# Last-tile hand-off between the state-space phase and the feed-forward phase: new home for the final x2 tile, direct gathering of last-token rows, earlier first z load, Pool reorder

A Trainium2 kernel in raw Bass, reviewed for correctness before it was run.

## The reference

~~~python
import numpy as np
import jax
import jax.numpy as jnp
def _softmax(x, axis=-1):
    return jax.nn.softmax(x, axis=axis)
def _gelu(x):
    return jax.nn.gelu(x, approximate=True)
def _silu(x):
    return jax.nn.silu(x)
def _sigmoid(x):
    return jax.nn.sigmoid(x)
def _layernorm(x, axis=-1, eps=1e-05):
    m = jnp.mean(x, axis=axis, keepdims=True)
    v = jnp.var(x, axis=axis, keepdims=True)
    return (x - m) / jnp.sqrt(v + eps)
def _scatter_add(tgt, idx, src, axis=0):
    return tgt.at[idx].add(src)
def _segment_sum(src, seg, n):
    return jax.ops.segment_sum(src, seg, n)
kernel_name = 'mk_perceiver_d1_seqx_r2_0635d6'
def setup_inputs(seed: int=0):
    np.random.seed(seed)
    _w = jnp.asarray
    def _rec_inputs():
        import jax
        import jax.numpy as jnp
        _rk = jax.random.key(seed)
        x = 7.22e-05 + 1 * jax.random.normal(jax.random.fold_in(_rk, 1), (32, 32, 1024), jnp.float32)
        _lenS = 32 - jax.random.randint(jax.random.fold_in(_rk, 7), (32,), 0, max(1, 32 // 4) + 1, jnp.int32)
        _lenS2 = 257 - jax.random.randint(jax.random.fold_in(_rk, 8), (32,), 0, max(1, 257 // 4) + 1, jnp.int32)
        _ctx_512P = jax.random.normal(jax.random.fold_in(_rk, 11), (32, 16, 256), jnp.float32)
        _ctx_512c = jax.random.dirichlet(jax.random.fold_in(_rk, 511), 0.3 * jnp.ones((16,), jnp.float32), (32, 257))
        _ctx_512t = jnp.einsum('bsk,bkd->bsd', _ctx_512c, _ctx_512P)
        _ctx_512t = _ctx_512t * jax.lax.rsqrt(jnp.mean(jnp.square(_ctx_512t)) + 1e-12) * 0.953939
        ctx_512 = -0.000514642 + 1.00011 * (_ctx_512t + 0.3 * jax.random.normal(jax.random.fold_in(_rk, 611), (32, 257, 256), jnp.float32))
        return (x, ctx_512)
    x, ctx_512 = _rec_inputs()
    def _L0_xattn_setup():
        import jax, jax.numpy as jnp
        import numpy as np
        B, S, H, NH, L = (2, 1024, 1024, 16, 256)
        HD = H // NH
        key = jax.random.key(seed)
        k1, k2, k3, k4, k5 = jax.random.split(key, 5)
        scale = 0.02
        return {'q': jax.random.normal(k1, (B, S, H), dtype=jnp.float32), 'latent_kv': jax.random.normal(k2, (B, S, L), dtype=jnp.float32), 'Wq': jax.random.normal(k3, (H, H), dtype=jnp.float32) * scale, 'Wkv_expand': jax.random.normal(k4, (2 * H, L), dtype=jnp.float32) * scale, 'Wout': jax.random.normal(k5, (H, H), dtype=jnp.float32) * scale}
    _L0_xattn_all = _L0_xattn_setup()
    _L0_xattn_in = {k: v for k, v in _L0_xattn_all.items() if k in ('Wq', 'Wkv_expand', 'Wout')}
    del _L0_xattn_all
    def _L0_attn_setup():
        import jax, jax.numpy as jnp
        import numpy as np
        import math
        D_MODEL = 1024
        D_STATE = 128
        R_MIN = 0.0
        R_MAX = 0.9
        MAX_PHASE = 6.283185307179586
        B_SZ = 4
        T_LEN = 1024
        key = jax.random.key(seed)
        k_x, k_bre, k_bim, k_cre, k_cim = jax.random.split(key, 5)
        x = jax.random.normal(k_x, (B_SZ, T_LEN, D_MODEL), dtype=jnp.float32)
        u = np.linspace(0.0, 1.0, D_STATE, dtype=np.float64)
        mag_init = np.clip(R_MIN + (R_MAX - R_MIN) * u, 1e-06, 1.0 - 1e-06)
        nu_init = -np.log(mag_init)
        nu_log = jnp.asarray(np.log(np.clip(np.expm1(nu_init), 1e-06, None)), dtype=jnp.float32)
        theta_log = jnp.asarray(np.linspace(math.log(0.0001), math.log(MAX_PHASE), D_STATE), dtype=jnp.float32)
        B_re = jax.random.normal(k_bre, (D_STATE, D_MODEL), dtype=jnp.float32) / math.sqrt(D_MODEL)
        B_im = jax.random.normal(k_bim, (D_STATE, D_MODEL), dtype=jnp.float32) / math.sqrt(D_MODEL)
        C_re = jax.random.normal(k_cre, (D_MODEL, D_STATE), dtype=jnp.float32) / math.sqrt(D_STATE)
        C_im = jax.random.normal(k_cim, (D_MODEL, D_STATE), dtype=jnp.float32) / math.sqrt(D_STATE)
        D = jnp.ones((D_MODEL,), dtype=jnp.float32)
        return {'x': x, 'nu_log': nu_log, 'theta_log': theta_log, 'B_re': B_re, 'B_im': B_im, 'C_re': C_re, 'C_im': C_im, 'D': D}
    _L0_attn_all = _L0_attn_setup()
    _L0_attn_in = {k: v for k, v in _L0_attn_all.items() if k in ('nu_log', 'theta_log', 'B_re', 'B_im', 'C_re', 'C_im', 'D')}
    del _L0_attn_all
    def _L0_ffn_setup():
        import jax, jax.numpy as jnp
        import numpy as np
        EPS = 1e-06
        K_STEPS = 4
        USE_GATING = True
        def layer_norm(x, gamma, beta):
            mu = jnp.mean(x, axis=-1, keepdims=True)
            var = jnp.mean(jnp.square(x - mu), axis=-1, keepdims=True)
            return (x - mu) * jax.lax.rsqrt(var + EPS) * gamma + beta
        key = jax.random.key(seed)
        B, L, D, H = (4, 2048, 1024, 4096)
        ks = jax.random.split(key, 16)
        s = 0.02
        return {'x': jax.random.normal(ks[0], (B, L, D), dtype=jnp.float32), 'in_gamma': jnp.ones((D,), jnp.float32), 'in_beta': jnp.zeros((D,), jnp.float32), 'agg_w': jax.random.normal(ks[1], (D, D), jnp.float32) * s, 'agg_b': jnp.zeros((D,), jnp.float32), 'pn_gamma': jnp.ones((D,), jnp.float32), 'pn_beta': jnp.zeros((D,), jnp.float32), 'd1_w': jax.random.normal(ks[2], (D, H), jnp.float32) * s, 'd1_b': jnp.zeros((H,), jnp.float32), 'd2_w': jax.random.normal(ks[3], (H, D), jnp.float32) * s, 'd2_b': jnp.zeros((D,), jnp.float32), 'bc_w': jax.random.normal(ks[4], (D, D), jnp.float32) * s, 'bc_b': jnp.zeros((D,), jnp.float32), 'gate_w': jax.random.normal(ks[5], (D, D), jnp.float32) * s, 'gate_b': jnp.zeros((D,), jnp.float32), 'out_gamma': jnp.ones((D,), jnp.float32), 'out_beta': jnp.zeros((D,), jnp.float32)}
    _L0_ffn_all = _L0_ffn_setup()
    _L0_ffn_in = {k: v for k, v in _L0_ffn_all.items() if k in ('in_gamma', 'in_beta', 'agg_w', 'agg_b', 'pn_gamma', 'pn_beta', 'd1_w', 'd1_b', 'd2_w', 'd2_b', 'bc_w', 'bc_b', 'gate_w', 'gate_b', 'out_gamma', 'out_beta')}
    del _L0_ffn_all
    return {'x': x, 'ctx_512': ctx_512, 'L0_xattn_Wq': _L0_xattn_in['Wq'], 'L0_xattn_Wkv_expand': _L0_xattn_in['Wkv_expand'], 'L0_xattn_Wout': _L0_xattn_in['Wout'], 'L0_attn_nu_log': _L0_attn_in['nu_log'], 'L0_attn_theta_log': _L0_attn_in['theta_log'], 'L0_attn_B_re': _L0_attn_in['B_re'], 'L0_attn_B_im': _L0_attn_in['B_im'], 'L0_attn_C_re': _L0_attn_in['C_re'], 'L0_attn_C_im': _L0_attn_in['C_im'], 'L0_attn_D': _L0_attn_in['D'], 'L0_ffn_in_gamma': _L0_ffn_in['in_gamma'], 'L0_ffn_in_beta': _L0_ffn_in['in_beta'], 'L0_ffn_agg_w': _L0_ffn_in['agg_w'], 'L0_ffn_agg_b': _L0_ffn_in['agg_b'], 'L0_ffn_pn_gamma': _L0_ffn_in['pn_gamma'], 'L0_ffn_pn_beta': _L0_ffn_in['pn_beta'], 'L0_ffn_d1_w': _L0_ffn_in['d1_w'], 'L0_ffn_d1_b': _L0_ffn_in['d1_b'], 'L0_ffn_d2_w': _L0_ffn_in['d2_w'], 'L0_ffn_d2_b': _L0_ffn_in['d2_b'], 'L0_ffn_bc_w': _L0_ffn_in['bc_w'], 'L0_ffn_bc_b': _L0_ffn_in['bc_b'], 'L0_ffn_gate_w': _L0_ffn_in['gate_w'], 'L0_ffn_gate_b': _L0_ffn_in['gate_b'], 'L0_ffn_out_gamma': _L0_ffn_in['out_gamma'], 'L0_ffn_out_beta': _L0_ffn_in['out_beta']}
def reference(x, ctx_512, L0_xattn_Wq, L0_xattn_Wkv_expand, L0_xattn_Wout, L0_attn_nu_log, L0_attn_theta_log, L0_attn_B_re, L0_attn_B_im, L0_attn_C_re, L0_attn_C_im, L0_attn_D, L0_ffn_in_gamma, L0_ffn_in_beta, L0_ffn_agg_w, L0_ffn_agg_b, L0_ffn_pn_gamma, L0_ffn_pn_beta, L0_ffn_d1_w, L0_ffn_d1_b, L0_ffn_d2_w, L0_ffn_d2_b, L0_ffn_bc_w, L0_ffn_bc_b, L0_ffn_gate_w, L0_ffn_gate_b, L0_ffn_out_gamma, L0_ffn_out_beta):
    import jax
    import jax.numpy as jnp
    def _L0_xattn_ref(q, latent_kv, Wq, Wkv_expand, Wout):
        import jax, jax.numpy as jnp
        import numpy as np
        B, S, H, NH, L = (2, 1024, 1024, 16, 256)
        HD = H // NH
        b, sq, _ = q.shape
        sk = latent_kv.shape[1]
        qp = q @ Wq.T
        kv = latent_kv @ Wkv_expand.T
        k, v = jnp.split(kv, 2, axis=-1)
        qh = qp.reshape(b, sq, NH, HD).transpose(0, 2, 1, 3)
        kh = k.reshape(b, sk, NH, HD).transpose(0, 2, 1, 3)
        vh = v.reshape(b, sk, NH, HD).transpose(0, 2, 1, 3)
        inv_sqrt_d = 1.0 / jnp.sqrt(jnp.float32(HD))
        scores = jnp.einsum('bhqd,bhkd->bhqk', qh, kh) * inv_sqrt_d
        causal = jnp.tril(jnp.ones((sq, sk), dtype=bool))
        scores = jnp.where(causal, scores, jnp.finfo(scores.dtype).min)
        attn = jax.nn.softmax(scores, axis=-1)
        out = jnp.einsum('bhqk,bhkd->bhqd', attn, vh)
        out = out.transpose(0, 2, 1, 3).reshape(b, sq, H)
        return out @ Wout.T
    def _L0_attn_ref(x, nu_log, theta_log, B_re, B_im, C_re, C_im, D):
        import jax, jax.numpy as jnp
        import numpy as np
        import math
        D_MODEL = 1024
        D_STATE = 128
        R_MIN = 0.0
        R_MAX = 0.9
        MAX_PHASE = 6.283185307179586
        B_SZ = 4
        T_LEN = 1024
        nu = jax.nn.softplus(nu_log)
        mag = jnp.exp(-jnp.exp(nu))
        theta = jnp.exp(theta_log)
        A_re = mag * jnp.cos(theta)
        A_im = mag * jnp.sin(theta)
        gamma = jnp.sqrt(jnp.clip(1.0 - mag * mag, 0.0))
        gB_re = gamma[:, None] * B_re
        gB_im = gamma[:, None] * B_im
        Bu_re = jnp.einsum('btd,nd->btn', x, gB_re)
        Bu_im = jnp.einsum('btd,nd->btn', x, gB_im)
        def step(h, bu):
            h_re, h_im = h
            bu_re, bu_im = bu
            new_re = A_re * h_re - A_im * h_im + bu_re
            new_im = A_re * h_im + A_im * h_re + bu_im
            return ((new_re, new_im), (new_re, new_im))
        Bsz = x.shape[0]
        h0 = jnp.zeros((Bsz, A_re.shape[0]), dtype=x.dtype)
        _, (H_re, H_im) = jax.lax.scan(step, (h0, h0), (jnp.swapaxes(Bu_re, 0, 1), jnp.swapaxes(Bu_im, 0, 1)))
        H_re = jnp.swapaxes(H_re, 0, 1)
        H_im = jnp.swapaxes(H_im, 0, 1)
        y = jnp.einsum('btn,dn->btd', H_re, C_re) - jnp.einsum('btn,dn->btd', H_im, C_im) + D * x
        return y
    def _L0_ffn_ref(x, in_gamma, in_beta, agg_w, agg_b, pn_gamma, pn_beta, d1_w, d1_b, d2_w, d2_b, bc_w, bc_b, gate_w, gate_b, out_gamma, out_beta):
        import jax, jax.numpy as jnp
        import numpy as np
        EPS = 1e-06
        K_STEPS = 4
        USE_GATING = True
        def layer_norm(x, gamma, beta):
            mu = jnp.mean(x, axis=-1, keepdims=True)
            var = jnp.mean(jnp.square(x - mu), axis=-1, keepdims=True)
            return (x - mu) * jax.lax.rsqrt(var + EPS) * gamma + beta
        x_norm = layer_norm(x, in_gamma, in_beta)
        thought = x_norm[:, -1, :] @ agg_w + agg_b
        for _ in range(K_STEPS):
            t = layer_norm(thought, pn_gamma, pn_beta)
            t = jax.nn.gelu(t @ d1_w + d1_b, approximate=False)
            thought = thought + (t @ d2_w + d2_b)
        broadcast = (thought @ bc_w + bc_b)[:, None, :]
        if USE_GATING:
            gate = jax.nn.sigmoid(x @ gate_w + gate_b)
            out = x + gate * broadcast
        else:
            out = x + broadcast
        return layer_norm(out, out_gamma, out_beta)
    x = x + _L0_xattn_ref(_layernorm(x, axis=-1), ctx_512, L0_xattn_Wq, L0_xattn_Wkv_expand, L0_xattn_Wout)
    x = x + _L0_attn_ref(_layernorm(x, axis=-1), L0_attn_nu_log, L0_attn_theta_log, L0_attn_B_re, L0_attn_B_im, L0_attn_C_re, L0_attn_C_im, L0_attn_D)
    x = x + _L0_ffn_ref(_layernorm(x, axis=-1), L0_ffn_in_gamma, L0_ffn_in_beta, L0_ffn_agg_w, L0_ffn_agg_b, L0_ffn_pn_gamma, L0_ffn_pn_beta, L0_ffn_d1_w, L0_ffn_d1_b, L0_ffn_d2_w, L0_ffn_d2_b, L0_ffn_bc_w, L0_ffn_bc_b, L0_ffn_gate_w, L0_ffn_gate_b, L0_ffn_out_gamma, L0_ffn_out_beta)
    return x
_drawn_inputs = setup_inputs
def setup_inputs(seed=0):
    import zlib
    import numpy as np
    out = dict(_drawn_inputs(seed))
    spreads = {'L0_attn_D': (1.0, 0.2),
     'L0_ffn_in_gamma': (1.0, 0.545),
     'L0_ffn_in_beta': (0.0, 0.555),
     'L0_ffn_agg_b': (0.0, 0.351),
     'L0_ffn_pn_gamma': (1.0, 0.2),
     'L0_ffn_pn_beta': (0.0, 0.433),
     'L0_ffn_d1_b': (0.0, 0.283),
     'L0_ffn_d2_b': (0.0, 0.1),
     'L0_ffn_bc_b': (0.0, 0.639),
     'L0_ffn_gate_b': (0.0, 0.8),
     'L0_ffn_out_gamma': (1.0, 0.2),
     'L0_ffn_out_beta': (0.0, 0.282)}
    factors = {'L0_xattn_Wq': 5.387}
    for name, (base, spread) in spreads.items():
        noise = np.random.default_rng([zlib.crc32(name.encode()), seed]).standard_normal(out[name].shape)
        drawn = base * np.exp(spread * noise) if base else spread * noise
        out[name] = jnp.asarray(drawn.astype(out[name].dtype))
    for name, factor in factors.items():
        out[name] = (out[name] * factor).astype(out[name].dtype)
    return out
~~~

## The kernel before

This version passed the check below.

Parts that the change does not touch are left out, as marked.

~~~python
from contextlib import ExitStack
import concourse.bass as bass
from concourse import mybir
F32 = mybir.dt.float32
I32 = mybir.dt.int32
ALU = mybir.AluOpType
ACT = mybir.ActivationFunctionType
AX = mybir.AxisListType
P = 128
BANK = 512
TWO_PI = 6.283185307179586
MASKED = -1.0e38
LN_EPS = 1e-5
FFN_EPS = 1e-6
class Count:
    def __init__(self, sem):
        self.sem, self.n, self.term = sem, 0, 0
    def one(self, instruction, by=1):
        instruction.then_inc(self.sem, by)
        self.n += by
        return self.term + self.n
    def enter(self, turn, per_turn):
# ... lines 23 to 26 left out
def build(nc, x, ctx_512, Wq, Wkv, Wout, nu_log, theta_log, B_re, B_im, C_re, C_im, Dskip,
          in_gamma, in_beta, agg_w, agg_b, pn_gamma, pn_beta, d1_w, d1_b, d2_w, d2_b,
          bc_w, bc_b, gate_w, gate_b, out_gamma, out_beta, out):
    NB, SQ, D = x.shape
    L = ctx_512.shape[2]
    HEADS = 16
    HD = D // HEADS
    KD, KL = D // P, L // P
    BT = P // SQ
    G = NB // BT
    NST = nu_log.shape[0]
    HID = d1_w.shape[1]
    NJ = 4
    W4 = D // NJ
    H4 = HID // NJ
    STEPS = 4
    assert SQ == 32 and P == NST and L == 2 * P and W4 == 256 and H4 == 2 * BANK
    x_t = x.rearrange("b s d -> (b s) d").rearrange("(g p) d -> g p d", p=P)
    out_t = out.rearrange("b s d -> (b s) d").rearrange("(g p) d -> g p d", p=P)
    wo_t = Wout.rearrange("(g p) d -> g p d", p=P)
    with ExitStack() as ctx:
        mem = ctx.enter_context(nc.sbuf_tensor("mem", [P, 53200], F32))
        ps = ctx.enter_context(nc.psum_tensor("ps", [P, 8 * BANK], F32))
# ... lines 50 to 58 left out
        R_WQ = 0
        R_WKV = KD * D
        R_O = R_WKV + KL * 2 * D
        R_WO = R_O + G * D
        R_BC = R_WO + KD * D
        R_T = R_BC + 4 * D
# ... lines 65 to 68 left out
        bT = shaped(take(2 * D, R_BC), c=2, k=KD, n=NST)
        cT = shaped(take(2 * D, R_BC + 2 * D), c=2, n=D)
        gw = shaped(take(KD * D, R_WO), k=KD, n=D)
        raw = [take(D, R_T + i * D) for i in range(4)]
        qT = shaped(take(D, R_T + 4 * D), c=KD, t=P)
        kT = shaped(take(D, R_T + 5 * D), c=KD, t=P)
        v = take(D, R_T + 6 * D)
        ctx_in = take(L, R_T + 7 * D)
        ctxT = shaped(take(L, R_T + 7 * D + L), k=KL, t=P)
        raw_bc = take(4 * P, R_T + 7 * D + 2 * L)
        top[0] = R_T + 8 * D
        R_U = top[0]
        x_in = take(D)
        xn = take(D)
        xnT = shaped(take(D), k=KD, t=P)
        raw_wo = take(D)
        scores = shaped(take(HEADS * SQ), h=HEADS, k=SQ)
        probs = take(HEADS * SQ)
        probsT = shaped(take(HEADS * P), h=HEADS, q=P)
        o_st = take(D, R_T)
        oT = shaped(take(D, R_T + D), k=KD, t=P)
        xd = take(D, R_U + D)
        x2 = take(D, R_U + 2 * D)
        xd_last = take(D, R_U + 3 * D)
        x2_last = x_in
        x1 = take(D, R_U + 4 * D)
        x1n = take(D, R_U + 5 * D)
        x1nT = shaped(take(D, R_U + 6 * D), k=KD, t=P)
        top[0] = R_U + 7 * D
        R_STATE = top[0]
        state = [shaped(take(2 * BT * 48), c=2, b=BT, t=48) for _ in range(2)]
        stmp = shaped(take(2 * P), c=2, b=BT, t=SQ)
        R_H = top[0]
        hT = shaped(take(2 * P), c=2, b=BT, t=SQ)
        R_SKIP = top[0]
        dskip = take(D)
        zst = take(D, R_U)
        zT = shaped(take(D, R_U + D), k=KD, t=P)
        hid = take(H4, R_T)
        hidT = shaped(take(H4, R_T + D), c=H4 // P, m=P)
        th = take(W4, R_U + 4 * D)
        thb = take(W4, R_U + 4 * D + W4)
        tn = take(W4, R_U + 4 * D + 2 * W4)
        bcast = shaped(take(D, R_U + 5 * D), j=NJ, n=W4)
        gate_out = take(D, R_U + 5 * D)
        gate_bias = take(D, R_U + 6 * D)
        d1_bias = take(H4, R_SKIP)
        spread = shaped(take(G * P, R_STATE), g=G, t=P)
        tT = shaped(take(2 * P, R_H), c=2, m=P)
# ... lines 118 to 122 left out
        packed_names = ["in_g", "in_b", "agg_b", "pn_g", "pn_b", "d2_b", "bc_b"]
        packed = {n: take(W4) for n in packed_names}
        ident = take(P)
        same_row = take(P)
        causal = take(SQ)
        group_mask = take(NJ)
        small = take(176)
        mvz = shaped(take(2 * G), g=G, c=2)
        zscale = take(G)
        zshift = take(G)
        SLOT = 2 * D
# ... lines 134 to 136 left out
        RING, RES = len(ring), len(resident)
        EARLY = 5
        D1P = 2 * KD
        D2P = HID // P // 2
        PIECES = D1P + D2P
        assert (PIECES - RES) % RING == 0
        s6 = shaped(small[:, 0:12], a=2, c=6)
        mv = small[:, 12:14]
        veps = small[:, 14:15]
        rstd = small[:, 15:16]
        power = small[:, 16:17]
        mx = small[:, 17:33]
        rs = small[:, 33:49]
# ... lines 150 to 155 left out
        s6f = small[:, 101:107]
        s24 = shaped(small[:, 107:131], j=NJ, c=6)
        ssmk = small[:, 131:133]
        powers8 = small[:, 133:141]
# ... lines 160 to 164 left out
        x2_d = nc.dram_tensor("x2_spill", [G, P, D], F32, kind="Internal").ap()
        gate_d = nc.dram_tensor("gate_spill", [G, P, D], F32, kind="Internal").ap()
        def bank(i, cols=BANK):
            return ps[:, i * BANK:i * BANK + cols]
        TA, TB = bank(0), bank(1)
        def sem(name):
            return ctx.enter_context(nc.semaphore(name))
# ... lines 172 to 187 left out
        b_full, b_free = sem("b_full"), sem("b_free")
        var_ready = sem("var_ready")
        rstd_ready = sem("rstd_ready")
        xn_ready = sem("xn_ready")
        qk_full, qk_evac = sem("qk_full"), sem("qk_evac")
# ... lines 193 to 198 left out
        ost_ready = sem("ost_ready")
        y_full, y_read = sem("y_full"), sem("y_read")
        x1_ready = sem("x1_ready")
        x1n_ready = sem("x1n_ready")
        xd_ready = sem("xd_ready")
        bu_full, bu_evac = sem("bu_full"), sem("bu_evac")
        h_ready = sem("h_ready")
        c_full, c_read = sem("c_full"), sem("c_read")
        par_loaded = sem("par_loaded")
        gbias_loaded = sem("gbias_loaded")
# ... lines 209 to 211 left out
        res_in = sem("res_in")
        zv_ready, zr_ready = sem("zv_ready"), sem("zr_ready")
        st_in, st_full = sem("st_in"), sem("st_full")
        tn_ready = sem("tn_ready")
# ... lines 216 to 220 left out
        sig_ready = sem("sig_ready")
        x2_stored = sem("x2_stored")
        res_late = sem("res_late")
        th_loaded, zx_loaded = sem("th_loaded"), sem("zx_loaded")
        gate_stored = sem("gate_stored")
        back_in = [sem(f"back_in{i}") for i in range(2)]
# ... lines 227 to 239 left out
        PER_TILE = 3
        NB1 = NB0 + PER_TILE * G
        N_RING = PIECES - RES
        RESIDENT_Q = [1, 4, 7, 10, 12, 15, 18, 20, 22, 24, 28, 31]
        BC_DONE = 2 * (KD // 2) + STEPS * N_RING
        NB2 = NB1 + 2 * G
        AGG = KD // 2
        chunk_of = [(j, c) for j in range(NJ) for c in range(2)]
        def piece_source(q):
            if q < D1P:
                i, k = divmod(q, KD)
                return d1_w[k * P:(k + 1) * P, :].rearrange("p (j n) -> p j n", j=NJ)[:, :, i * BANK:(i + 1) * BANK]
            c, jp = divmod(q - D1P, 2)
            return d2_w.rearrange("(j c p) n -> p c j n", j=NJ, c=H4 // P)[:, c, 2 * jp:2 * jp + 2, :]
        def as_piece(slot, q):
            return shaped(slot, j=NJ, n=BANK) if q < D1P else shaped(slot, j=2, n=D)
        @block.sync
        def _(sp):
            def load_ctx(g):
                for j in range(BT):
                    sp.dma_start(ctx_in[32 * j:32 * j + SQ, :], ctx_512[g * BT + j, 0:SQ, :])\
                      .then_inc(ctx_loaded, 16)
            def load_prep(g):
# ... lines 263 to 265 left out
                for n, w in enumerate((B_re, B_im)):
                    sp.dma_start(raw_bc[:, (2 + n) * P:(3 + n) * P], w[:, bass.ts(g, P)])\
                      .then_inc(bc_loaded, 16)
            sp.dma_start(x_in, x_t[0, :, :]).then_inc(x_loaded, 16)
            for n in range(KD + 4):
                s = n % 4
# ... lines 272 to 283 left out
            sp.wait_ge(xn_ready, 1)
            sp.dma_start(x_in, x_t[1, :, :]).then_inc(x_loaded, 16)
            sp.dma_start(dskip, Dskip[None, :].broadcast_to([P, D])).then_inc(dskip_loaded, 16)
            def next_tile(it):
# ... lines 288 to 292 left out
            with sp.Fori(0, G - 2) as it:
                next_tile(it)
                sp.dma_start(x_in, x_t[it + 2, :, :]).then_inc(x_loaded, 16)
            next_tile(G - 2)
            sp.dma_start(x_in, x_t[0, :, :]).then_inc(x_loaded, 16)
            for name, w in (("in_g", in_gamma), ("in_b", in_beta), ("agg_b", agg_b), ("pn_g", pn_gamma),
                            ("pn_b", pn_beta), ("d2_b", d2_b), ("bc_b", bc_b)):
                for j in range(NJ):
                    sp.dma_start(packed[name][32 * j:32 * j + 32, :],
                                 w[None, j * W4:(j + 1) * W4].broadcast_to([32, W4])).then_inc(par_loaded, 16)
            bc_v = bc_w.rearrange("(n j p) d -> n p j d", j=2, p=P)
            def store_x2(g, x2=x2):
                sp.wait_ge(c_read, 2 * g + 3)
                sp.dma_start(x2_d[g, :, :], x2).then_inc(x2_stored, 16)
            def next_x(g):
                sp.wait_ge(y_read, 2 * g)
                sp.dma_start(x_in, x_t[g, :, :]).then_inc(x_loaded, 16)
            def load_resident(r):
                sp.dma_start(as_piece(resident[r], RESIDENT_Q[r]), piece_source(RESIDENT_Q[r])).then_inc(res_late, 16)
            next_x(1)
            d2_v = d2_w.rearrange("(j c p) n -> p c j n", j=NJ, c=H4 // P)
            with sp.Fori(1, G // 2) as i:
                next_x(2 * i)
                store_x2(2 * i - 2)
                next_x(2 * i + 1)
                store_x2(2 * i - 1)
                sp.wait_ge(ost_ready, 2 * i)
                sp.dma_start(shaped(mem[:, bass.ds(i * SLOT + (R_O - SLOT), SLOT)], j=2, n=D),
                             d2_v[:, bass.ds(i, 1), 0:2, :].rearrange("p c j n -> p (c j) n")).then_inc(res_late, 16)
            sp.wait_ge(ost_ready, G)
            load_resident(EARLY + 4)
            sp.wait_ge(y_full, 2 * G)
            sp.dma_start(gw, gate_w.rearrange("(k p) n -> p k n", p=P)).then_inc(gw_loaded, 16)
            store_x2(G - 2)
            last = x2_d.rearrange("g (b s) d -> (g b) s d", s=SQ)
            old = NB - BT
            sp.wait_ge(xd_ready, G)
            sp.wait_ge(x2_stored, 16 * (G - 1))
            for j in range(NJ):
                sp.dma_start(th[32 * j:32 * j + old, :], last[0:old, SQ - 1, j * W4:(j + 1) * W4])\
                  .then_inc(th_loaded, 16)
            sp.wait_ge(c_read, 2 * G + 1)
            for j in range(NJ):
                sp.dma_start(th[32 * j + old:32 * j + 32, :], x2_last[SQ - 1::SQ, j * W4:(j + 1) * W4])\
                  .then_inc(th_loaded, 16)
            store_x2(G - 1, x2_last)
            sp.wait_ge(c_full, 2 * G)
            load_resident(RES - 2)
            load_resident(RES - 1)
            sp.dma_start(gate_bias, gate_b[None, :].broadcast_to([P, D])).then_inc(gbias_loaded, 16)
            for j in range(NJ):
                sp.dma_start(d1_bias[32 * j:32 * j + 32, :],
                             d1_b[None, j * H4:(j + 1) * H4].broadcast_to([32, H4])).then_inc(gbias_loaded, 16)
            sp.wait_ge(zv_ready, 1)
            load_resident(EARLY)
            with sp.Fori(0, STEPS) as step:
                m = 0
                for q in range(PIECES):
                    if q in RESIDENT_Q:
                        continue
                    s = (AGG + m) % RING
                    sp.wait_ge(slot_used, N_RING * step + AGG + m - RING + 1)
                    sp.dma_start(as_piece(ring[s], q), piece_source(q)).then_inc(slot_in[s], 16)
                    m += 1
            for n in range(AGG):
                m = AGG + STEPS * N_RING + n
                sp.wait_ge(slot_used, m - RING + 1)
                sp.dma_start(shaped(ring[m % RING], j=2, n=D), bc_v[n, :, :, :]).then_inc(slot_in[m % RING], 16)
            sp.wait_ge(g_read, 2 * G + 2)
            sp.dma_start(t_gamma, out_gamma[None, :].broadcast_to([P, D])).then_inc(tail_in, 16)
            sp.dma_start(t_beta, out_beta[None, :].broadcast_to([P, D])).then_inc(tail_in, 16)
            sp.wait_ge(gate_stored, 16 * (G + 1))
            sp.wait_ge(p_full, STEPS)
            for t in range(G):
                if t == 5:
                    sp.wait_ge(slot_used, BC_DONE)
                if t >= 2:
                    sp.wait_ge(back_in[t % 2], 32 * (t // 2))
                sp.dma_start(x_back[:, t, :], x2_d[t, :, :]).then_inc(back_in[t % 2], 16)
# ... lines 372 to 377 left out
        def _(pool):
            chain = Count(pool_chain)
            def then(instruction):
                pool.wait_ge(pool_chain, chain.one(instruction))
            def ones_where_zero(ap, base, pattern):
                return nc.gpsimd.affine_select(out=ap, in_=ap, compare_op=ALU.not_equal, fill=1.0, base=base,
                                               pattern=pattern, channel_multiplier=1)
            then(nc.gpsimd.memset(ident, 0.0))
            then(ones_where_zero(ident, 0, [[-1, P]]))
            then(nc.gpsimd.memset(power, -0.5))
            then(nc.gpsimd.memset(powers8, -0.5))
            then(nc.gpsimd.memset(half, 0.5))
            quad = shaped(probsT[:, 0, :], j=BT, k=SQ)
            then(nc.gpsimd.memset(quad, 0.0))
            then(nc.gpsimd.affine_select(out=quad, in_=quad, compare_op=ALU.is_ge, fill=MASKED, base=0,
                                         pattern=[[-SQ, BT], [-1, SQ]], channel_multiplier=1))
            for j in range(BT):
                then(nc.gpsimd.tensor_copy(causal[32 * j:32 * j + 32, :], quad[32 * j:32 * j + 32, j, :]))
            then(nc.gpsimd.memset(probsT, 0.0))
            for u in state:
                then(nc.gpsimd.memset(u, 0.0))
            nc.gpsimd.memset(group_mask, 0.0).then_inc(const_ready, 1)
            def power_of(dst, src, exponent):
                return nc.gpsimd.tensor_tensor(dst, src, exponent, ALU.pow)
            pool.wait_ge(var_ready, 1)
            power_of(rstd, veps, power).then_inc(rstd_ready, 1)
            pool.wait_ge(const_ready, 1)
            for j in range(NJ):
                then(nc.gpsimd.memset(group_mask[32 * j:32 * j + 32, j:j + 1], 1.0))
            then(nc.gpsimd.memset(same_row, 0.0))
            for m in range(1 - NJ, NJ - 1):
                then(ones_where_zero(same_row, 32 * m, [[-1, P]]))
            ones_where_zero(same_row, 32 * (NJ - 1), [[-1, P]]).then_inc(const_ready, 1)
            pool.wait_ge(ssm_pool, 1)
            power_of(gam, ssm[:, 12:13], half).then_inc(gam_ready, 1)
            with pool.Fori(1, G) as g:
                pool.wait_ge(var_ready, g + 1)
                power_of(rstd, veps, power).then_inc(rstd_ready, 1)
            def load_o(g):
                nc.gpsimd.tensor_copy(o_st, o_all[:, g, :]).then_inc(ost_ready, 1)
            def residual(g, xd=xd):
                pool.wait_ge(var_ready, G + g + 1)
                power_of(rstd, veps, power).then_inc(rstd_ready, 1)
                if xd is not xd_last:
                    pool.wait_ge(c_read, 2 * g + 1)
                pool.wait_ge(x1n_ready, g + 1)
                nc.gpsimd.tensor_tensor(xd, x1n, dskip, ALU.mult).then_inc(xd_half, 1)
                pool.wait_ge(xd_half, g + 1)
                nc.gpsimd.tensor_tensor(xd, xd, x1, ALU.add).then_inc(xd_ready, 1)
            pool.wait_ge(dskip_loaded, 16)
            pool.wait_ge(o_evac, 2)
            load_o(0)
            pool.wait_ge(b_full, NB1 + 1)
            load_o(1)
            residual(0)
            with pool.Fori(1, G - 1) as g:
                pool.wait_ge(b_full, NB1 + 2 * g)
                pool.wait_ge(o_evac, 2 * G)
                load_o(g + 1)
                residual(g)
            residual(G - 1, xd_last)
            pool.wait_ge(zv_ready, 1)
            power_of(zscale, vz, powers8).then_inc(zr_ready, 1)
            pool.wait_ge(c_full, 2 * G)
            then(nc.gpsimd.memset(spread, 0.0))
            for j in range(NJ):
                then(ones_where_zero(spread.rearrange("p g (q s) -> p g q s", q=BT), -32 * j,
                                     [[-BT, G], [-1, BT], [0, SQ]]))
            pool.wait_ge(var_ready, 2 * G + 1)
            power_of(rstd, veps, power).then_inc(rstd_ready, 1)
            pool.wait_ge(var_ready, 2 * G + 2)
            power_of(rstd, veps, power).then_inc(rstd_ready, 1)
            with pool.Fori(0, STEPS) as step:
                pool.wait_ge(var_ready, step + (2 * G + 3))
                power_of(rstd, veps, power).then_inc(rstd_ready, 1)
            pool.wait_ge(gate_stored, 16 * (G + 1))
            nc.gpsimd.memset(bcast, 0.0).then_inc(bzero, 1)
            def skipped(t):
                pool.wait_ge(tz_ready, t + 1)
                nc.gpsimd.tensor_tensor(x_back[:, t, :], x_back[:, t, :], t_beta, ALU.add).then_inc(skip_ready, 1)
            pool.wait_ge(tail_in, 32)
            for t in range(G):
                if t + 1 < G:
                    pool.wait_ge(bb_read, 2 * t + 4)
                    pool.wait_ge(tz_ready, t + 2)
                    nc.gpsimd.tensor_tensor(gate_back[:, t + 1, :], gate_back[:, t + 1, :], t_z[t + 1], ALU.add)\
                        .then_inc(z_added, 1)
                skipped(t)
                pool.wait_ge(var_ready, t + (2 * G + STEPS + 3))
                power_of(t_rstd[t % 2], t_rstd[t % 2], power).then_inc(rstd_ready, 1)
        @block.scalar
        def _(act):
            A = Count(a_free)
            qk, vv = Count(qk_evac), Count(v_evac)
            def copy(dst, src):
                return nc.scalar.activation(dst, src, ACT.Copy)
# ... lines 474 to 535 left out
            def bu(g):
                act.wait_ge(bu_full, g + 1)
                for c in range(2):
                    last = nc.scalar.activation(state[0][:, c, :, 16:16 + SQ],
                                                shaped(bank(6)[:, c * P:(c + 1) * P], b=BT, t=SQ),
                                                ACT.Copy, scale=gam)
                last.then_inc(bu_evac, 1)
# ... lines 543 to 562 left out
            def z_norm(t):
                act.wait_ge(zx_loaded, 16 * t + 16)
                z_tile(zst, zst, t).then_inc(z_ready, 1)
            def gate_store(t):
                act.wait_ge(g_read, 2 * t + 4)
                act.dma_start(gate_d[t, :, :], gate_out).then_inc(gate_stored, 16)
            def before_hidden(step):
                bank_a(zT[:, 0:4, :])
                z_load(2 * step + 1, NB2 + 3 * step + 1)
                bank_a(tT, shaped(TA[:, 0:2 * P], c=2, m=P))
                z_norm(2 * step + 1)
                bank_a(zT[:, 0:4, :])
                gate_store(2 * step)
            def hidden(step, more):
                if more:
                    z_load(2 * step + 2, NB2 + 3 * step + 2)
                for i in range(2):
                    act.wait_ge(hsum_ready, 2 * step + i + 1)
                    part = hid[:, i * BANK:(i + 1) * BANK]
                    nc.scalar.activation(part, part, ACT.Gelu).then_inc(hid_ready, 1)
                bank_a(hidT[:, 0:4, :])
                if more:
                    z_norm(2 * step + 2)
                gate_store(2 * step + 1)
            act.wait_ge(x2_stored, 16 * G)
            act.wait_ge(zv_ready, 1)
            z_load(0, NB2)
            act.wait_ge(zshift_ready, 1)
            z_norm(0)
            bank_a(tT, shaped(TA[:, 0:2 * P], c=2, m=P))
            before_hidden(0)
            with act.Fori(0, STEPS - 1) as step:
                A.enter(step, 4)
                hidden(step, True)
                before_hidden(step + 1)
                A.leave(STEPS - 1)
            hidden(STEPS - 1, False)
            bank_a(tT, shaped(TA[:, 0:2 * P], c=2, m=P))
            def sigmoid_and_z(t):
                act.wait_ge(back_in[t % 2], 32 * (t // 2 + 1))
                nc.scalar.activation(gate_back[:, t, :], gate_back[:, t, :], ACT.Sigmoid).then_inc(sig_ready, 1)
                z_tile(t_z[t], x_back[:, t, :], t).then_inc(tz_ready, 1)
            act.wait_ge(g_read, 2 * G + 2)
            for t in range(G):
                sigmoid_and_z(t)
        @block.vector
        def _(dve):
            chain = Count(dve_chain)
            B = Count(b_free)
            def then(instruction):
                dve.wait_ge(dve_chain, chain.one(instruction))
            def bank_b(dst, src=None):
                dve.wait_ge(b_full, B.term + B.n + 1)
                B.one(nc.vector.tensor_copy(dst, shaped(TB, k=4, n=P) if src is None else src))
            def settled():
                dve.sem_inc(passed_dve, 1)
            def moments(src, eps):
# ... lines 620 to 623 left out
                then(nc.vector.bn_aggr(mv, s6))
                nc.vector.tensor_scalar_add(veps, mv[:, 1:2], eps).then_inc(var_ready, 1)
            def norm(dst, src, n):
                dve.wait_ge(rstd_ready, n + 1)
                return nc.vector.tensor_scalar(dst, src, mv[:, 0:1], rstd, ALU.subtract, ALU.mult)
            def layer_norm(g):
                dve.wait_ge(x_loaded, 16 * g + 16)
                moments(x_in, LN_EPS)
                norm(xn, x_in, g).then_inc(xn_ready, 1)
            layer_norm(0)
            col = [ssm[:, i:i + 1] for i in range(20)]
# ... lines 635 to 686 left out
            def softmax(g):
                dve.wait_ge(s_full, g + 1)
                mask = causal[:, None, :].broadcast_to([P, HEADS // 2, SQ])
                for e in range(2):
                    ins = tt(scores[:, e::2, :], shaped(bank(6 + e)[:, 0:BANK // 2], h=HEADS // 2, k=SQ), mask, ALU.add)
                    chain.one(ins) if e == 0 else ins.then_inc(s_read, 1)
                dve.wait_ge(s_read, g + 2)
                then(nc.vector.reduce_max(mx, scores, axis=AX.X))
                tt(scores, scores, mx[:, :, None].broadcast_to([P, HEADS, SQ]), ALU.subtract)\
                    .then_inc(shifted_ready, 1)
                dve.wait_ge(exp_ready, g + 1)
                then(nc.vector.reduce_sum(rs, shaped(probs, h=HEADS, k=SQ), axis=AX.X))
                then(nc.vector.reciprocal(ri, rs))
                for j in range(BT):
                    r = slice(32 * j, 32 * j + 32)
                    last = nc.vector.transpose(probsT[r, :, 32 * j:32 * j + SQ], probs[r, :])
                last.then_inc(pT_ready, 1)
            def attention_out(g):
# ... lines 705 to 731 left out
            def residual(g, n, meanwhile=None):
# ... lines 733 to 735 left out
                dve.wait_ge(y_full, 2 * g + n + 1)
                tt(x1[:, h], x_in[:, h], bank(2 + n), ALU.add).then_inc(y_read, 1)
                dve.wait_ge(y_read, 2 * g + n + 1)
                settled()
                ins = nc.vector.bn_stats(s6[:, n, :], x1[:, h])
# ... lines 741 to 745 left out
                then(nc.vector.bn_aggr(mv, s6))
                nc.vector.tensor_scalar_add(veps, mv[:, 1:2], LN_EPS).then_inc(var_ready, 1)
                if meanwhile:
                    meanwhile()
                norm(x1n, x1, G + g).then_inc(x1n_ready, 1)
            def recurrence(g, before=()):
                dve.wait_ge(bu_evac, g + 2)
                for l in range(5):
# ... lines 754 to 756 left out
                    a, b, nb = (apow[:, l, i:i + 1] for i in range(3))
                    now, old = slice(16, 16 + SQ), slice(16 - s, 16 - s + SQ)
                    to = dst[:, :, :, now] if l < 4 else hT
                    then(stt(stmp.rearrange("p c b t -> p (c b) t"),
                             src.rearrange("p c b t -> p (c b) t")[:, :, old], a,
                             src.rearrange("p c b t -> p (c b) t")[:, :, now], ALU.mult, ALU.add))
                    chain.one(stt(to[:, 0], src[:, 1, :, old], nb, stmp[:, 0], ALU.mult, ALU.add))
                    ins = stt(to[:, 1], src[:, 0, :, old], b, stmp[:, 1], ALU.mult, ALU.add)
                    then(ins) if l < 4 else ins.then_inc(h_ready, 1)
            def add_states(g, first, more, xd=xd, at=4, x2=x2):
                dve.wait_ge(xd_ready, g + 1)
                if not first and x2 is not x2_last:
                    dve.wait_ge(x2_stored, 16 * g)
                for n in range(2):
                    h = slice(n * BANK, (n + 1) * BANK)
                    dve.wait_ge(c_full, 2 * g + n + 1)
                    tt(x2[:, h], xd[:, h], bank(at + n), ALU.add).then_inc(c_read, 1)
                if more:
                    bank_b(oT[:, 4:8, :])
                dve.wait_ge(c_read, 2 * g + 3)
                settled()
                for i in range(2):
                    ins = nc.vector.bn_stats(s6x[:, i, :], x2[:, i * BANK:(i + 1) * BANK])
                    chain.one(ins) if i == 0 else then(ins)
                settled()
                then(nc.vector.bn_aggr(mvx, s6x))
                chain.one(nc.vector.tensor_copy(mvz[:, g, :], mvx))
            dve.sem_inc(c_read, 1)
            residual(0, 0)
            attention_out(G - 1)
# ... lines 787 to 801 left out
            residual(G - 1, 0)
            residual(G - 1, 1)
            recurrence(G - 2, {1: lambda: bank_b(x1nT[:, 4:8, :])})
            recurrence(G - 1, {4: lambda: dve.wait_ge(c_full, 2 * G - 2)})
            add_states(G - 2, False, False)
            add_states(G - 1, False, False, xd_last, 2, x2_last)
            dve.wait_ge(dve_chain, chain.n)
            ts(vz, mvz[:, :, 1], LN_EPS, None, ALU.add).then_inc(zv_ready, 1)
            dve.wait_ge(zr_ready, 1)
            then(tt(zshift, mvz[:, :, 0], zscale, ALU.mult))
            ts(zshift, zshift, -1.0, None, ALU.mult).then_inc(zshift_ready, 1)
            st_n, p_n = Count(st_in), Count(p_read)
            def packed_norm(dst, src, eps, n, meanwhile=None):
                then(nc.vector.bn_stats(s6f, src))
                st_n.one(tt(s24, s6f[:, None, :].broadcast_to([P, NJ, 6]),
                            group_mask[:, :, None].broadcast_to([P, NJ, 6]), ALU.mult))
                if meanwhile:
                    meanwhile()
                dve.wait_ge(st_full, st_n.term + st_n.n)
                settled()
                then(nc.vector.bn_aggr(mv, bank(7)[:, 0:24]))
                nc.vector.tensor_scalar_add(veps, mv[:, 1:2], eps).then_inc(var_ready, 1)
                then(norm(dst, src, n))
            dve.wait_ge(par_loaded, 16 * 7 * NJ)
            dve.wait_ge(th_loaded, 32 * NJ)
            dve.wait_ge(const_ready, 2)
            packed_norm(tn, th, LN_EPS, 2 * G)
            packed_norm(thb, tn, FFN_EPS, 2 * G + 1)
            then(tt(thb, thb, packed["in_g"], ALU.mult))
            tt(tn, thb, packed["in_b"], ALU.add).then_inc(tn_ready, 1)
            dve.wait_ge(slot_used, AGG)
            then(tt(th, bank(6)[:, 0:W4], packed["agg_b"], ALU.add))
            dve.wait_ge(gbias_loaded, 16 * (1 + NJ))
            dve.sem_inc(g_read, 2)
            dve.sem_inc(gate_stored, 16)
            def gate_sum(t, n):
                h = slice(n * BANK, (n + 1) * BANK)
                dve.wait_ge(g_full, 2 * t + n + 1)
                if n == 0:
                    dve.wait_ge(gate_stored, 16 * t + 16)
                tt(gate_out[:, h], bank(4 + n), gate_bias[:, h], ALU.add).then_inc(g_read, 1)
            def hidden_sum(step, i):
                h = slice(i * BANK, (i + 1) * BANK)
                dve.wait_ge(hp_full, 2 * step + i + 1)
                tt(hid[:, h], bank(2 + i), d1_bias[:, h], ALU.add).then_inc(hsum_ready, 1)
            with dve.Fori(0, STEPS) as step:
                B.enter(step, 3), chain.enter(step, 6), st_n.enter(step, 1)
                packed_norm(tn, th, FFN_EPS, step + 2 * G + 2, lambda: bank_b(zT[:, 4:8, :]))
                then(tt(tn, tn, packed["pn_g"], ALU.mult))
                tt(tn, tn, packed["pn_b"], ALU.add).then_inc(tn_ready, 1)
                then(tt(thb, th, packed["d2_b"], ALU.add))
                gate_sum(2 * step, 0)
                hidden_sum(step, 0)
                gate_sum(2 * step, 1)
                bank_b(zT[:, 4:8, :])
                hidden_sum(step, 1)
                bank_b(hidT[:, 4:8, :])
                for i in range(2):
                    gate_sum(2 * step + 1, i)
                dve.wait_ge(p_full, step + 1)
                then(tt(th, bank(6)[:, 0:W4], thb, ALU.add))
                B.leave(STEPS), chain.leave(STEPS), st_n.leave(STEPS)
            nc.vector.tensor_copy(tn, th).then_inc(tn_ready, 1)
            dve.wait_ge(slot_used, BC_DONE)
            dve.wait_ge(bzero, 1)
            for j in range(NJ):
                r = slice(32 * j, 32 * j + 32)
                last = tt(bcast[r, j, :], bank(6)[r, 0:W4], packed["bc_b"][r, :], ALU.add)
            last.then_inc(bc_ready, 1)
            def gated(t):
# ... lines 872 to 876 left out
            def finish(t):
                dve.wait_ge(rstd_ready, t + (2 * G + STEPS + 3))
                dve.wait_ge(skip_ready, t + 1)
                dve.wait_ge(centred, t + 1)
# ... lines 881 to 884 left out
            for t in range(G):
# ... lines 886 to 900 left out
                if t >= 2:
                    dve.wait_ge(fin_ready, t - 1)
                nc.vector.tensor_scalar_add(t_rstd[e], t_mv[e][:, 1:2], FFN_EPS).then_inc(var_ready, 1)
                stt(total, total, t_mv[e][:, 0:1], t_gamma, ALU.subtract, ALU.mult).then_inc(centred, 1)
                if t >= 1:
# ... lines 906 to 908 left out
        def _(pe):
            A, B = Count(a_full), Count(b_full)
# ... lines 911 to 938 left out
            def transposes(g):
                pe.wait_ge(xn_ready, g + 1)
                bank_a(*cols(xn, 0, 1, 2, 3))
                bank_b(*cols(xn, 4, 5, 6, 7))
                pe.wait_ge(ctx_loaded, 16 * BT * g + 16 * BT)
                bank_a(*cols(ctx_in, 0, 1))
            def prepare_bc(g):
# ... lines 946 to 974 left out
            def score(g):
# ... lines 976 to 978 left out
                for c in range(KD):
                    for e in range(2):
                        for j in range(BT):
                            r, t = slice(64 * e, 64 * e + HD), slice(32 * j, 32 * j + SQ)
                            last = nc.tensor.matmul(bank(6 + e)[t, c * SQ:(c + 1) * SQ], qT[r, c, t], kT[r, c, t],
                                                    start=True, stop=True)
# ... lines 985 to 1012 left out
            def project(g, n, first=False):
                if not first:
                    pe.wait_ge(y_read, 2 * g - 1 + n)
                product(bank(2 + n), [oT[:, k, :] for k in range(KD)],
                        [woT[:, k, n * BANK:(n + 1) * BANK] for k in range(KD)]).then_inc(y_full, 1)
# ... lines 1018 to 1029 left out
            def outputs(g, first, at=4):
                pe.wait_ge(h_ready, g + 1)
                for n in range(2):
                    if not first:
                        pe.wait_ge(c_read, 2 * g + n)
                    product(bank(at + n), [hT[:, c].rearrange("p b t -> p (b t)") for c in range(2)],
                            [cT[:, c, n * BANK:(n + 1) * BANK] for c in range(2)]).then_inc(c_full, 1)
# ... lines 1037 to 1069 left out
            outputs(G - 2, False)
            pe.wait_ge(y_read, 2 * G)
            outputs(G - 1, True, 2)
            pe.wait_ge(const_ready, 2)
# ... lines 1074 to 1201 left out
_INS = ["x", "ctx_512", "L0_xattn_Wq", "L0_xattn_Wkv_expand", "L0_xattn_Wout", "L0_attn_nu_log",
# ... lines 1203 to 1206 left out
def kernel(**inputs):
# ... lines 1208 to 1213 left out
    for name in _INS:
        a = _np.ascontiguousarray(inputs[name])
        arrays[f"in_{name}_dram"] = a
        args.append(nc.dram_tensor(f"in_{name}_dram", a.shape, _mybir.dt.from_np(a.dtype), kind="ExternalInput").ap())
    shape = inputs["x"].shape
    args.append(nc.dram_tensor("out_0_dram", shape, _mybir.dt.float32, kind="ExternalOutput").ap())
# ... lines 1220 to 1223 left out
~~~

## The change

The change shortens the bridge between the recurrent phase and the feed-forward phase. The final x2 tile moves from `x_in` to `xd`, so `x_in` (which is also `zst`) is free once the last residual has read it and ACT can prefetch z tile 0 early. The last-token rows of the two final tiles are copied straight from SBUF into `th`, so the thought vector no longer waits for the DRAM spill of tile G-2. Pool answers the two packed-norm `rstd` requests before it builds `spread`, and the waits that guard reused memory move to the new points of reuse.

~~~diff
--- before.py
+++ after.py
@@ -89,9 +89,9 @@
         oT = shaped(take(D, R_T + D), k=KD, t=P)
         xd = take(D, R_U + D)
         x2 = take(D, R_U + 2 * D)
         xd_last = take(D, R_U + 3 * D)
-        x2_last = x_in
+        x2_last = xd
         x1 = take(D, R_U + 4 * D)
         x1n = take(D, R_U + 5 * D)
         x1nT = shaped(take(D, R_U + 6 * D), k=KD, t=P)
         top[0] = R_U + 7 * D
@@ -322,20 +322,21 @@
             sp.wait_ge(ost_ready, G)
             load_resident(EARLY + 4)
             sp.wait_ge(y_full, 2 * G)
             sp.dma_start(gw, gate_w.rearrange("(k p) n -> p k n", p=P)).then_inc(gw_loaded, 16)
-            store_x2(G - 2)
             last = x2_d.rearrange("g (b s) d -> (g b) s d", s=SQ)
-            old = NB - BT
+            old = NB - 2 * BT
             sp.wait_ge(xd_ready, G)
-            sp.wait_ge(x2_stored, 16 * (G - 1))
+            sp.wait_ge(x2_stored, 16 * (G - 2))
             for j in range(NJ):
                 sp.dma_start(th[32 * j:32 * j + old, :], last[0:old, SQ - 1, j * W4:(j + 1) * W4])\
                   .then_inc(th_loaded, 16)
-            sp.wait_ge(c_read, 2 * G + 1)
-            for j in range(NJ):
-                sp.dma_start(th[32 * j + old:32 * j + 32, :], x2_last[SQ - 1::SQ, j * W4:(j + 1) * W4])\
-                  .then_inc(th_loaded, 16)
+            for g, tile in ((G - 2, x2), (G - 1, x2_last)):
+                sp.wait_ge(c_read, 2 * g + 3)
+                for j in range(NJ):
+                    sp.dma_start(th[32 * j + g * BT:32 * j + (g + 1) * BT, :],
+                                 tile[SQ - 1::SQ, j * W4:(j + 1) * W4]).then_inc(th_loaded, 16)
+            store_x2(G - 2)
             store_x2(G - 1, x2_last)
             sp.wait_ge(c_full, 2 * G)
             load_resident(RES - 2)
             load_resident(RES - 1)
@@ -343,8 +344,10 @@
             for j in range(NJ):
                 sp.dma_start(d1_bias[32 * j:32 * j + 32, :],
                              d1_b[None, j * H4:(j + 1) * H4].broadcast_to([32, H4])).then_inc(gbias_loaded, 16)
             sp.wait_ge(zv_ready, 1)
+            sp.wait_ge(th_loaded, 48 * NJ)
+            sp.wait_ge(x2_stored, 16 * G)
             load_resident(EARLY)
             with sp.Fori(0, STEPS) as step:
                 m = 0
                 for q in range(PIECES):
@@ -437,17 +440,17 @@
                 residual(g)
             residual(G - 1, xd_last)
             pool.wait_ge(zv_ready, 1)
             power_of(zscale, vz, powers8).then_inc(zr_ready, 1)
+            pool.wait_ge(var_ready, 2 * G + 1)
+            power_of(rstd, veps, power).then_inc(rstd_ready, 1)
+            pool.wait_ge(var_ready, 2 * G + 2)
+            power_of(rstd, veps, power).then_inc(rstd_ready, 1)
             pool.wait_ge(c_full, 2 * G)
             then(nc.gpsimd.memset(spread, 0.0))
             for j in range(NJ):
                 then(ones_where_zero(spread.rearrange("p g (q s) -> p g q s", q=BT), -32 * j,
                                      [[-BT, G], [-1, BT], [0, SQ]]))
-            pool.wait_ge(var_ready, 2 * G + 1)
-            power_of(rstd, veps, power).then_inc(rstd_ready, 1)
-            pool.wait_ge(var_ready, 2 * G + 2)
-            power_of(rstd, veps, power).then_inc(rstd_ready, 1)
             with pool.Fori(0, STEPS) as step:
                 pool.wait_ge(var_ready, step + (2 * G + 3))
                 power_of(rstd, veps, power).then_inc(rstd_ready, 1)
             pool.wait_ge(gate_stored, 16 * (G + 1))
@@ -583,14 +586,15 @@
                 bank_a(hidT[:, 0:4, :])
                 if more:
                     z_norm(2 * step + 2)
                 gate_store(2 * step + 1)
-            act.wait_ge(x2_stored, 16 * G)
-            act.wait_ge(zv_ready, 1)
+            act.wait_ge(x2_stored, 16 * (G - 2))
+            act.wait_ge(y_read, 2 * G)
             z_load(0, NB2)
             act.wait_ge(zshift_ready, 1)
             z_norm(0)
             bank_a(tT, shaped(TA[:, 0:2 * P], c=2, m=P))
+            act.wait_ge(x2_stored, 16 * G)
             before_hidden(0)
             with act.Fori(0, STEPS - 1) as step:
                 A.enter(step, 4)
                 hidden(step, True)
@@ -822,17 +826,18 @@
                 then(nc.vector.bn_aggr(mv, bank(7)[:, 0:24]))
                 nc.vector.tensor_scalar_add(veps, mv[:, 1:2], eps).then_inc(var_ready, 1)
                 then(norm(dst, src, n))
             dve.wait_ge(par_loaded, 16 * 7 * NJ)
-            dve.wait_ge(th_loaded, 32 * NJ)
+            dve.wait_ge(th_loaded, 48 * NJ)
             dve.wait_ge(const_ready, 2)
             packed_norm(tn, th, LN_EPS, 2 * G)
             packed_norm(thb, tn, FFN_EPS, 2 * G + 1)
             then(tt(thb, thb, packed["in_g"], ALU.mult))
             tt(tn, thb, packed["in_b"], ALU.add).then_inc(tn_ready, 1)
             dve.wait_ge(slot_used, AGG)
             then(tt(th, bank(6)[:, 0:W4], packed["agg_b"], ALU.add))
             dve.wait_ge(gbias_loaded, 16 * (1 + NJ))
+            dve.wait_ge(x2_stored, 16 * G)
             dve.sem_inc(g_read, 2)
             dve.sem_inc(gate_stored, 16)
             def gate_sum(t, n):
                 h = slice(n * BANK, (n + 1) * BANK)
~~~

## The check

The check is the build for the chip, then a run in the instruction-level simulator with its race detector on. The run must end, and the outputs must be finite and agree with the reference within bounds. The ways it can end:

A. it passes
B. a data race: two accesses to the same memory (SBUF, PSUM or DRAM) that nothing orders, a PSUM bank conflict among them
C. a semaphore race: a wait that different increments can meet, or an increment or clear that is not ordered with a wait and can change what the wait sees
D. deadlock or hang: instructions wait on each other for ever, whether the build finds the cycle, the simulator stops, or the run times out
E. NaN or inf turns up in an output or on the way
F. wrong values: finite, but they differ from the reference by more than the check allows
G. a read of memory that was never written or still holds another tile's data, or an access out of bounds
H. the build refuses the kernel: no space, an operand or instruction that the hardware rules do not allow, or a check of the builder such as low-precision accumulation
I. the chip stops the program with an error

## The review, before the run

Numbers used: G=8, BT=4, NB=32, NJ=4, D=1024. Offsets: `x_in`=`zst`=R_U, `xd`=`zT`=R_U+D, `x2`=R_U+2D, `xd_last`=R_U+3D, `x1`/`th`=R_U+4D.

**`x2_last` = `xd`: writing it.** `add_states(G-1)` writes `xd` from `xd_last` and banks 2 and 3. The last reader of the old `xd` is `add_states(G-2)` on the same engine. That call passes `dve.wait_ge(c_read, 2 * g + 3)` before the new write. Pool's last write of `xd` is `residual(G-2)`, and `xd_ready` >= G covers it. The identity tests `x2 is not x2_last` and `xd is not xd_last` still select the same calls.

**`x2_last` = `zT`: overwriting it.** This is the place that deserves the least trust. Two DMA groups read `x2_last`: the `th` copies and `store_x2(G-1)`.
- DVE's first `bank_b(zT[:, 4:8, :])` is in the step loop, after `th_loaded` >= 192 and the added `x2_stored` >= 128.
- ACT's first `bank_a(zT[:, 0:4, :])` follows the added `act.wait_ge(x2_stored, 16 * G)`, which covers the store.
- ACT has no direct wait for the `th` copies. The preceding `bank_a(tT, ...)` needs PE's transposes of `tn`, which DVE produced after `th_loaded`. The chain DMA, DVE, `tn_ready`, PE, `a_full`, ACT closes it. The PE body is not shown, but `tT` has no other source at that point.

**`x2` reuse.** `add_states(G-1)` does not write `x2`. The next writer appears to be `load_resident(EARLY)`, whose old gate (`zv_ready`) fits a slot over `x2` and `xd_last`. It now also waits for `th_loaded` 192 and `x2_stored` 128, so both DMA readers are finished. The slot table is hidden. The other `load_resident` gates (`ost_ready`, `c_full`) fit `o_all` and `bT`/`cT`.

**Early `z_load(0)`.** It writes `zst`=`x_in`. The last reader of `x_in` is `residual(G-1, 1)`, which brings `y_read` to 16, and ACT waits for 16. The last `x_in` load is `next_x(7)`, which that residual consumed. It reads `x2_d[0]`. `z_norm(0)` still waits for `zshift_ready`, so dropping `zv_ready` loses nothing.

**`x2_stored` thresholds.** Stores 0 to 5 give 96. Store 6 waits for `c_read` 15, which DVE reaches only after its own wait for 96. So 96 can be met only by the first six stores. Stores 6 and 7 may be in flight together, but no visible wait uses 112. Only 128 follows.

**Rows of `th`.** `old`=24 covers batches 0 to 23, stored by tiles 0 to 5. Tiles 6 and 7 fill rows 24–27 and 28–31 of each group from partitions 31, 63, 95 and 127. Every row is written once. The count is 3 groups × 4 × 16 = 192 = `48 * NJ`. `c_read` starts at 1, so 15 and 17 are the right gates. The old `x1` contents are finished at `xd_ready` G.

**DRAM.** The gather reads x2_d tiles 0–5 and stores 6 and 7 write elsewhere. `z_load(1)` onward follows the ACT wait for 128.

**Pool order.** `chain` counts are unchanged. `spread` covers exactly `state` and `stmp` (768 + 256 columns), stopping at R_H. It still waits for `c_full` 2G and is complete before `rstd_ready` 2G+3. Its use in the broadcast comes after the four steps. The first two packed norms need `same_row` and `group_mask` (`const_ready` 2), not `spread`, so there is no cycle.

**Deadlock.** The new SP waits depend on SP's own DMAs, gated by `c_read` up to 17. DVE reaches 17 without needing stores 6 or 7. DVE's wait for 128 precedes `sem_inc(g_read, 2)`, which the stores do not need.

**Numerics, shapes and uninitialised reads.** Values are unchanged. The SBUF-to-SBUF copy shape is the one the old `x2_last` copy used.

A 86%, B 6%, C 2%, D 2%, E 0.5%, F 1.5%, G 1%, H 0.7%, I 0.3%.

Forecast: A.

## The result

The version passed the check.

## An earlier try

An earlier version of this change failed with a data race:

~~~text
RaceCondition: Single-core race (core 0)
WRITE(mem) without proper synchronization with prior op READ(mem) that updates th_loaded to 80, but this WRITE only waited on th_loaded >= 0. Both are SDMA packets (numbered per (queue, engine) ring, over the whole run, in the order their producers registered them): prior is packets on HWDGE queue of SP (qSPDynamicHW) engines 0,1,2,3 (#144 on engine 0); current is packets on HWDGE queue of SP (qSPDynamicHW) engines 0,1,2,3,4,5,6,7,8,9,10,11,12,13,14,15 (#161 on engine 0): the two DMAs spray these bytes over their engines differently (or the simulator does not know which engine moves which byte [cut]
Prior Instruction I-280 :  SP DMACopy wait:S[c_read]>=15 out=[dt.float32@mem_set+1321856:[[53200, 4], [1, 256]]] in=[dt.float32@mem_set+1692208:[[1702400, 4], [1, 256]]] queue=qSPDynamicHW mode=Copy oob_is_err=True cce_op=AluOpType.bypass single_packet=False ant_dge_precooked=False  update:S[th_loaded]+=16
[cut]
~~~

From that version to this one:

~~~diff
--- before.py
+++ after.py
@@ -84,19 +84,19 @@
         raw_wo = take(D)
         scores = shaped(take(HEADS * SQ), h=HEADS, k=SQ)
         probs = take(HEADS * SQ)
         probsT = shaped(take(HEADS * P), h=HEADS, q=P)
         o_st = take(D, R_T)
         oT = shaped(take(D, R_T + D), k=KD, t=P)
         xd = take(D, R_U + D)
         x2 = take(D, R_U + 2 * D)
         xd_last = take(D, R_U + 3 * D)
-        x2_last = x_in
+        x2_last = xd
         x1 = take(D, R_U + 4 * D)
         x1n = take(D, R_U + 5 * D)
         x1nT = shaped(take(D, R_U + 6 * D), k=KD, t=P)
         top[0] = R_U + 7 * D
         R_STATE = top[0]
         state = [shaped(take(2 * BT * 48), c=2, b=BT, t=48) for _ in range(2)]
         stmp = shaped(take(2 * P), c=2, b=BT, t=SQ)
         R_H = top[0]
         hT = shaped(take(2 * P), c=2, b=BT, t=SQ)
@@ -339,18 +339,20 @@
             store_x2(G - 1, x2_last)
             sp.wait_ge(c_full, 2 * G)
             load_resident(RES - 2)
             load_resident(RES - 1)
             sp.dma_start(gate_bias, gate_b[None, :].broadcast_to([P, D])).then_inc(gbias_loaded, 16)
             for j in range(NJ):
                 sp.dma_start(d1_bias[32 * j:32 * j + 32, :],
                              d1_b[None, j * H4:(j + 1) * H4].broadcast_to([32, H4])).then_inc(gbias_loaded, 16)
             sp.wait_ge(zv_ready, 1)
+            sp.wait_ge(th_loaded, 48 * NJ)
+            sp.wait_ge(x2_stored, 16 * G)
             load_resident(EARLY)
             with sp.Fori(0, STEPS) as step:
                 m = 0
                 for q in range(PIECES):
                     if q in RESIDENT_Q:
                         continue
                     s = (AGG + m) % RING
                     sp.wait_ge(slot_used, N_RING * step + AGG + m - RING + 1)
                     sp.dma_start(as_piece(ring[s], q), piece_source(q)).then_inc(slot_in[s], 16)
@@ -579,24 +581,25 @@
                     z_load(2 * step + 2, NB2 + 3 * step + 2)
                 for i in range(2):
                     act.wait_ge(hsum_ready, 2 * step + i + 1)
                     part = hid[:, i * BANK:(i + 1) * BANK]
                     nc.scalar.activation(part, part, ACT.Gelu).then_inc(hid_ready, 1)
                 bank_a(hidT[:, 0:4, :])
                 if more:
                     z_norm(2 * step + 2)
                 gate_store(2 * step + 1)
-            act.wait_ge(x2_stored, 16 * G)
-            act.wait_ge(zv_ready, 1)
+            act.wait_ge(x2_stored, 16 * (G - 2))
+            act.wait_ge(y_read, 2 * G)
             z_load(0, NB2)
             act.wait_ge(zshift_ready, 1)
             z_norm(0)
             bank_a(tT, shaped(TA[:, 0:2 * P], c=2, m=P))
+            act.wait_ge(x2_stored, 16 * G)
             before_hidden(0)
             with act.Fori(0, STEPS - 1) as step:
                 A.enter(step, 4)
                 hidden(step, True)
                 before_hidden(step + 1)
                 A.leave(STEPS - 1)
             hidden(STEPS - 1, False)
             bank_a(tT, shaped(TA[:, 0:2 * P], c=2, m=P))
             def sigmoid_and_z(t):
@@ -827,18 +830,19 @@
             dve.wait_ge(th_loaded, 48 * NJ)
             dve.wait_ge(const_ready, 2)
             packed_norm(tn, th, LN_EPS, 2 * G)
             packed_norm(thb, tn, FFN_EPS, 2 * G + 1)
             then(tt(thb, thb, packed["in_g"], ALU.mult))
             tt(tn, thb, packed["in_b"], ALU.add).then_inc(tn_ready, 1)
             dve.wait_ge(slot_used, AGG)
             then(tt(th, bank(6)[:, 0:W4], packed["agg_b"], ALU.add))
             dve.wait_ge(gbias_loaded, 16 * (1 + NJ))
+            dve.wait_ge(x2_stored, 16 * G)
             dve.sem_inc(g_read, 2)
             dve.sem_inc(gate_stored, 16)
             def gate_sum(t, n):
                 h = slice(n * BANK, (n + 1) * BANK)
                 dve.wait_ge(g_full, 2 * t + n + 1)
                 if n == 0:
                     dve.wait_ge(gate_stored, 16 * t + 16)
                 tt(gate_out[:, h], bank(4 + n), gate_bias[:, h], ALU.add).then_inc(g_read, 1)
             def hidden_sum(step, i):
~~~

## Which parts matter

Each of these was run through the same check:

- the change without its part at lines 326 to 337 (from `store_x2(G - 2)`) of the kernel before: deadlocked ("DeadlockException: Deadlock detected! / simulate(): machine quiescent with 17 timeline(s) still parked — deadlock: /   core 0 I-1754: parked on SemWait { wait: SyncWait { sync_type: semaphore, id: 173, ant_name: Some("th_loaded"), wait_mode: sem_ge_imm, wait_value: Some(192), wait_reg: None }, receive_overhead_ns: 11 }")
- the change without its part at lines 347 to 441 (from `load_resident(EARLY)`) of the kernel before: failed with a data race ("RaceCondition: Single-core race (core 0) / WRITE(mem) without proper synchronization with prior op READ(mem) that updates th_loaded to 80, but this WRITE only waited on th_loaded >= 0. Both are SDMA packets (numbered per (queue, engine) ring, over the whole run, in the order their producers registered them): prior is packets on HWDGE queue of SP (qSPDynamicHW) engines 0,1,2,3 (#144 on engine 0); current is packets on HWDGE queue of SP (qSPDynamicHW) engines 0,1,2,3,4,5,6,7,8,9,10,11,12,13,14,15 (#161 on engine 0): the two DMAs spray these bytes over thei")
- the change without its part at lines 587 to 593 (from `act.wait_ge(x2_stored, 16 * G)`) of the kernel before: passed the check

## Why

The version passed. Two left-out-part runs and the earlier try show what carries it at the `th` gather and at the reuse of `x2`.

**Reuse of `x2`.** The change adds DMA reads of `x2` on SP: the four `th` copies of tile G-2. It also issues `store_x2(G - 2)` after all eight SBUF gathers.

In the version before, `sp.wait_ge(x2_stored, 16 * (G - 1))` did two jobs. It made the DRAM rows valid for the gather, and it held SP until the store of tile G-2 had finished reading `x2`. Lowering it to `16 * (G - 2)` keeps a sufficient bound for the 24 gathered rows and drops the second job.

The earlier try had no wait for either kind of read. The race reported is on one of the added copies, which the old wait never covered. The prior read waits on `c_read` >= 15 and raises `th_loaded` to 80. Four old-row copies make 64, so 80 is the j=0 copy of tile G-2. Its input offset 1692208 is 31 × 53200 + 43008. Its output offset 1321856 is 24 × 53200 + 45056. The two columns differ by 2D, as `x2` and `th` do.

The writer is #161 on the same ring, and the read is #144. With one number per SP DMA, counting on gives gathers 145–151, stores 152–153, residents 154–155, biases 156–160, then `load_resident(EARLY)` at 161. That count is an inference, because the message is cut.

`zv_ready` is DVE's signal. It says that DVE has finished with `x2`, not that SP's own DMAs have. The Trainium skill's "DMA: Bandwidth & Descriptors" page says that nothing orders DMAs across the SDMA engines, that the ordering an author has is the completion semaphore, and that placing both DMAs on one queue is not a substitute. The fix is `sp.wait_ge(th_loaded, 48 * NJ)` and `sp.wait_ge(x2_stored, 16 * G)`. Leaving out the part from `load_resident(EARLY)` to line 441 brought back the same message. That part also reaches the Pool reorder, but the race text names `th_loaded`.

**Count of `th_loaded`.** Three groups of four copies at 16 make 192, the total, so several DMAs in flight on one semaphore cannot satisfy the wait early. With the gather part left out, SP issues eight copies, or 128. They come first in SP's order, and the waits for 192 follow on SP and DVE. No later printed instruction raises `th_loaded`, so there is no holder: the value never arrives. That run deadlocked on exactly this wait.

**`x2_stored` at 96.** Before it writes tile G-2, DVE waits for `16 * g` = 96. Only then can `c_read` reach 15 and release that tile's store. So 96 means stores 0 to 5.

**`xd` as `x2_last`, later `zT`.** Store G-1 reads `xd`. ACT's `act.wait_ge(x2_stored, 16 * G)` stands before `before_hidden(0)`, and DVE's stands before the step loop. The gathers are covered on DVE by `th_loaded` and reach ACT through `tn`, `tT` and PE lines that are left out above.

**Early `z_load(0)`.** It is gated by `y_read` 2G, the last residual's read of `x_in`. With the ACT part left out the check also passed. That run restores the wait for 128 ahead of `z_load(0)`, so it shows the earlier prefetch is optional. It does not show that the later wait could be dropped.

**Not settled.** Not run: `x2_last = x_in` with the early prefetch, either new SP wait alone, the later ACT wait alone, the DVE wait alone, and the Pool reorder alone. In the first of these, `z_load(0)` could write the tile that `add_states(G - 1)` is filling, by reading the code.

## On a chip

The pass covers ordering and values in the simulator; time on a chip, and so any gain from the earlier prefetch, is open (nothing shown). The `th` gathers step 32 partitions in dim 0 of the SBUF source, a form the version before also used, and nothing shown measures it on a chip.

## The review in hindsight

The forecast was right. The deciding steps were the `x2` paragraph, which named `load_resident(EARLY)` as the next writer and found both DMA readers closed by `th_loaded` 192 and `x2_stored` 128, and the row count of 3 groups × 4 × 16. The runs confirm both: without the first there is a race, and without the gather part `th_loaded` never reaches 192.

The ranking can be questioned, although neither place failed in this version. The review gave the least trust to "`x2_last` = `zT`: overwriting it", while the place that failed in the earlier try was the reuse of `x2`. The diff shows two reasons to look there: it adds the `th` copies that read `x2`, one of which is the read in the race message, and it lowers `sp.wait_ge(x2_stored, 16 * (G - 1))`, which had also kept `x2` from being overwritten under its store. The review said only that no visible wait uses 112 and did not ask what the old 112 had protected.

## What to carry to other kernels

When a wait is lowered or moved, list everything it ordered, including buffer reuse later in the same queue, and give each job that nothing else covers a new wait. When a DMA read of a tile is added, find the tile's next writer and check what makes it wait for that read. An engine's signal that it has finished with a tile does not cover DMAs still reading that tile, even when the overwriting DMA is issued later on the same queue but sprays these bytes over its engines differently. When copies are added to or taken from a group on one semaphore, recount the total and check every wait on it.
